# A change to a kernel

A Trainium2 kernel in raw Bass. Each change is traced through the code before it is run; then its result is given, and at the end why.

## The inputs

From the reference program:

~~~python
kernel_name = 'mk_xattn_ffn_d1_seqx_r2_5c1a54'
~~~

The reference program's inputs, by name, type and shape:

~~~text
x: float32 [2, 1024, 2048]
ctx_4096: float32 [2, 2048, 2048]
L0_xattn_x1_scale: float32 [1]
L0_xattn_x1_zp: float32 [1]
L0_xattn_x2_scale: float32 [1]
L0_xattn_x2_zp: float32 [1]
L0_ffn_w_gate: float32 [1024, 2048]
L0_ffn_s_wgate: float32 [1024]
L0_ffn_w_up: float32 [1024, 2048]
L0_ffn_s_wup: float32 [1024]
L0_ffn_w_down: float32 [2048, 1024]
L0_ffn_s_wdown: float32 [2048]
L0_ffn_inv_gate: float32 [2048]
L0_ffn_inv_up: float32 [2048]
L0_ffn_inv_inter: float32 [1024]
~~~

## The kernel

This version passes the check below. Parts that the changes do not touch are left out, as marked.

~~~python
import concourse.bass as bass
from concourse import mybir
from contextlib import ExitStack
EPS = 1e-5
QUANT_FLOOR = 1e-8
INV_QMAX = 1.0 / 127.0
LIMIT = 10.0
CENTRE = 128.0
EXPONENT = 0x7F800000
def build(nc, x, ctx_in, s1_in, z1_in, s2_in, z2_in, w_gate, sw_gate, w_up, sw_up, w_down, sw_down,
          inv_gate, inv_up, inv_inter, out):
    fp32, fp16, bf16 = mybir.dt.float32, mybir.dt.float16, mybir.dt.bfloat16
# ... lines 13 to 15 left out
    B, M, D = x.shape
    I = w_gate.shape[0]
    P = 128
    NT = B * M // P
    TB = NT // B
    KT = D // P
    KI = I // P
    CW = 512
    NCH = D // CW
    BLK = 4
    G1 = NT * NCH
    XR = 6
    CS = 5
    QUADS = B * NCH * 4
    LASTROW = NT // BLK * NCH - 1
# ... lines 31 to 33 left out
    x2_d = nc.dram_tensor("x2_scratch", (NT * P, D), fp32).ap()
    qi_d = nc.dram_tensor("qi_scratch", (NT * P, I), fp16).ap()
    rs_d = nc.dram_tensor("row_scales", (2 * I + D,), fp32).ap()
    with ExitStack() as stack:
        base = (nc.sbuf_base + 63) // 64 * 64
        KB = 1024
        def at(name, kb, shape, dt):
            return nc.alloc_sbuf_tensor_at(name, shape, dt, offset=base + int(kb * KB))
        def sem(name):
            return stack.enter_context(nc.semaphore(name))
        slots_c = at("ctx_slots", 0, [P, 8, KT, CW], fp16)
        slots_w = at("gate_up_slots", 0, [P, 8, KT, 2, CW // 2], fp16)
        slots_d = at("down_slots", 0, [P, 8, KI, 2, CW], fp16)
        X = at("x_tiles", 80, [P, XR, D], fp32)
        Z = 128
        cst = at("ctx_stage", Z, [P, 2, 4, CW], fp32)
        cst_more = [at("ctx_stage2", Z + 16, [P, 4, CW], fp32), at("ctx_stage3", 64, [P, 4, CW], fp32),
                    at("ctx_stage4", 72, [P, 4, CW], fp32)]
        wst = [at("w_stage0", Z + 16, [P, D], fp32), at("w_stage1", Z, [P, D], fp32)]
        whi = [at("w_hi0", Z + 24, [P, D], fp16), at("w_hi1", Z + 8, [P, D], fp16)]
        wlo = [at("w_lo0", Z + 12, [P, D], fp16), at("w_lo1", Z + 36, [P, D], fp16)]
# ... lines 55 to 61 stand in the diff
        swgu_b = at("gate_up_scales_b", Z, [P, 4, CW], fp32)
        gu = at("gate_and_up", Z + 8, [P, 2, CW], fp32)
        invi_b = at("inv_inter_b", Z + 12, [P, I], fp32)
        inter = at("inter_bf16", Z + 24, [P, I], bf16)
        qi8 = at("qi_i8", Z + 24, [P, I], i8)
        qi16 = at("qi_f16", Z + 26, [P, I], fp16)
        QT = [at("qT_even", Z + 28, [P, 2, KT, P], fp16), at("qT_odd", Z + 16, [P, 2, KT, P], fp16)]
        invu_b = at("inv_up_b", Z + 36, [P, D], fp32)
        invg_b = at("inv_gate_b", Z + 44, [P, D], fp32)
        bufB = at("xsu", Z + 52, [P, D], fp32)
        q8 = at("q_i8", Z + 60, [P, D], i8)
        bufA = at("x2_then_xsg", Z + 62, [P, D], fp32)
        hb = at("h_bf16", Z + 70, [P, D], bf16)
        q16 = at("q_f16", Z + 74, [P, D], fp16)
        tmp = at("down_tmp", Z, [P, 4, CW], fp32)
        qiT = at("qiT", Z + 36, [P, XR, KI, P], fp16)
        swd_b = at("down_scale_b", Z + 52, [P, NCH, CW], fp32)
        dst = [at("d_stage0", Z + 62, [P, I], fp32), at("d_stage1", Z + 70, [P, I], fp32)]
        dhi = [at("d_hi0", Z + 66, [P, I], fp16), at("d_hi1", Z + 74, [P, I], fp16)]
        dlo = [at("d_lo0", Z + 68, [P, I], fp16), at("d_lo1", Z + 76, [P, I], fp16)]
        djunk = [at("d_abs_junk0", Z + 66, [P, I], bf16), at("d_abs_junk1", Z + 74, [P, I], bf16)]
        ones = at("ones", Z + 78, [P, P], fp16)
        smalls = at("small_operands", Z + 78.25, [P, 384], fp32)
        assert base + (Z + 79.75) * KB <= nc.sbuf_usable_end
# ... lines 86 to 97 left out
        qp = small(4)
# ... lines 99 to 102 left out
        sw = small(2 * KI + KT)
# ... lines 104 to 108 left out
        ps = stack.enter_context(nc.psum_tensor("ps", [P, 8, CW], fp32))
        params_in, sw_in, setup = sem("params_in"), sem("sw_in"), sem("setup")
# ... lines 111 to 113 left out
        q1t_ready = [sem(f"q1t_ready{i}") for i in range(BLK)]
        x2_stored = [sem(f"x2_stored{i}") for i in range(BLK)]
        c_loaded = [sem(f"c_loaded{i}") for i in range(5)]
        c_quant, c_cast = sem("c_quant"), sem("c_cast")
        acc_step, acc_ready, colsum_done, colbias_ready = sem("acc_step"), sem("acc_ready"), sem("colsum_done"), sem("colbias_ready")
        pe_done, evac_done, xadj_done = sem("pe_done"), sem("evac_done"), sem("xadj_done")
        pool_chain, stats_ready = sem("pool_chain"), sem("stats_ready")
        w_loaded = [sem("w_loaded0"), sem("w_loaded1")]
        hi_moved = [sem("hi_moved0"), sem("hi_moved1")]
        lo_moved = [sem("lo_moved0"), sem("lo_moved1")]
        swa_ready = sem("swa_ready")
        wsum_ready, wsc_step, wsc_ready = sem("wsum_ready"), sem("wsc_step"), sem("wsc_ready")
        hi_ready, lo_ready = sem("hi_ready"), sem("lo_ready")
# ... lines 127 to 131 left out
        xs_ready = [sem("xsg_ready"), sem("xsu_ready")]
        q8_ready = [sem("qg8_ready"), sem("qu8_ready")]
        q16_ready = [sem("qg16_ready"), sem("qu16_ready")]
        qT_ready = [[sem(f"q{n}T_ready{s}") for s in range(2)] for n in "gu"]
        q_step, silu_ready, ev_step = sem("q_step"), sem("silu_ready"), sem("ev_step")
        qi8_ready, qi16_ready, qi_stored = sem("qi8_ready"), sem("qi16_ready"), sem("qi_stored")
        qiT_ready = [sem(f"qiT_ready{s}") for s in range(XR)]
        x2r_loaded = [sem(f"x2r_loaded{s}") for s in range(XR)]
# ... lines 140 to 146 stand in the diff
        chunk_of = [c + NCH * (m // TB) for m, c in groups]
# ... lines 148 to 164 stand in the diff
        jobs_until = [max(n for n, job in enumerate(jobs) if job[0] == k) + 1 for k in range(8)]
        NJ = 2 * KI
        def w_rows(n):
            part, t = jobs[n]
            if part >= 4:
                return w_down[((part - 4) * 4 + t) * P:((part - 4) * 4 + t + 1) * P, :]
# ... lines 171 to 177 stand in the diff
        FIRST = XR * NCH
        groups3 = [(g % XR, g // XR) for g in range(FIRST)]
        def halves(ap):
            return ap.rearrange("p (a b) -> p a b", a=2)
# ... lines 182 to 191 left out
        def _(sp):
            def load_x(m):
                if m >= XR:
                    sp.wait_ge(x2_stored[(m - XR) % BLK], 16 * ((m - XR) // BLK + 1))
                sp.dma_start(X[:, m % XR, :], x_f[m * P:(m + 1) * P, :]).then_inc(x_loaded[m % XR], 16)
            def transpose_x(m):
# ... lines 198 to 234 stand in the diff
                    sp.wait_ge(pe_done, free_at[slot])
                    if slot >= 5:
                        for m in ((10, 11) if slot == 7 else range(NT - BLK, NT)):
                            sp.wait_ge(x2_stored[m % BLK], 16 * (m // BLK + 1))
                    cols = slice(t % 2 * P, (t % 2 + 1) * P)
                    to = [slots_w[:, slot, :, hl, cols] for hl in range(2)]
                    hi, lo = whi[n % 2], wlo[LO_OF[n]]
                else:
                    slot = D_SLOT[k - 4]
# ... lines 244 to 255 stand in the diff
                sp.wait_ge(c_cast, QUADS)
                sp.wait_ge(x2_stored[0], 16)
                sp.dma_start(bufA[:, :], x2_d[0:P, :]).then_inc(x2_loaded, 16)
                sp.wait_ge(pe_done, last_group[11] + 1)
                sp.dma_start(invg_b[:, :], inv_gate.partition_broadcast(P)).then_inc(invg_in, 16)
            def load_invu_first():
                sp.wait_ge(xadj_done, G1)
                sp.dma_start(bufB[:, :], inv_up.partition_broadcast(P)).then_inc(invu_first, 16)
            def transpose_q(which, t, s):
# ... lines 265 to 269 left out
                sp.dma_start_transpose(QT[s][:, which, :, :], q16[:, :]).then_inc(qT_ready[which][s], 16)
            def load_x2(t):
                wait_apart(sp, q8_ready[0], t)
                sp.dma_start(bufA[:, :], x2_d[ds(t * P, P), :]).then_inc(x2_loaded, 16)
            def store_qi(t):
                wait_apart(sp, qi16_ready, t + 1)
# ... lines 276 to 296 stand in the diff
                move_w(n)
            transpose_q(0, 1, 1)
            for b in range(2):
                sp.wait_ge(lo_moved[b], 16 * KI)
            sp.dma_start(invu_b[:, :], inv_up.partition_broadcast(P)).then_inc(invu_in, 16)
            sp.dma_start(invi_b[:, :], inv_inter.partition_broadcast(P)).then_inc(invi_in, 16)
            load_x2(2)
            transpose_q(1, 1, 1)
            def position2(t, s):
                store_qi(t - 1)
                transpose_q(0, t + 1, 1 - s)
                if not isinstance(t, int) or t + 2 < NT:
                    load_x2(t + 2)
                transpose_q(1, t + 1, 1 - s)
            with sp.Fori(0, NT // 2 - 2) as p:
                position2(p * 2 + 1, 1)
# ... lines 313 to 320 stand in the diff
            def slot3(t):
                return t if t < XR else (t - XR) % 5
            def fetch_qi(t):
# ... lines 324 to 328 left out
            def store_out(t):
                q = slot3(t)
                sp.wait_ge(res_ready, FIRST - XR + t + 1 if t < XR else t * NCH + NCH)
                sp.dma_start(out_f[t * P:(t + 1) * P, :], X[:, q, :]).then_inc(out_stored[q], 16)
            sp.wait_ge(xs_ready[1], NT)
# ... lines 334 to 336 left out
            for n in range(NJ + 4, NJ + 7):
                move_w(n)
# ... lines 339 to 341 left out
            move_w(NJ + 7)
            for t in range(3, XR):
                fetch_x2(t)
            for n in range(NJ + 8, NJ + 10):
                move_w(n)
# ... lines 347 to 360 left out
        def _(act):
            act.preload_act_table(ACT.Silu)
            def load_quad(q):
                j, kq = q // 4, q % 4
                if before[q] is not None:
                    act.wait_ge(c_quant, before[q] + 1)
                act.dma_start(stages[stage_of[q]],
                              ctx_f[j // NCH, :, 4 * kq:4 * kq + 4, (j % NCH) * CW:(j % NCH + 1) * CW])\
                   .then_inc(c_loaded[stage_of[q]], 16)
            def cast_quad(q):
                j, kq = q // 4, q % 4
                act.wait_ge(c_quant, q + 1)
                for new in range(QUADS):
                    if before[new] == q:
                        load_quad(new)
                if j >= CS:
# ... lines 377 to 382 stand in the diff
                act.wait_ge(ln_ready, m + 1)
                act.wait_ge(x_loaded[m % XR], 16 * (m // XR + 1))
                if m >= 1:
                    act.wait_ge(xq_ready, m)
# ... lines 387 to 395 stand in the diff
                if j >= CS:
# ... lines 397 to 402 stand in the diff
                act.wait_ge(w_loaded[b], 16 * (n // 2 + 1))
                if n >= 2 and n not in (NJ, NJ + 1):
                    act.wait_ge(hi_moved[b], 16 * (n // 2))
                nc.scalar.activation(junk[:, :], stage[:, :], ACT.Abs, accum_out=wsum[:, b:b + 1]).then_inc(wsum_ready, 1)
            def split_hi(n):
                b = n % 2
                stage, hi = (wst[b], whi[b]) if n < NJ else (dst[b], dhi[b])
                act.wait_ge(wsc_ready, n + 1)
                nc.scalar.activation(hi[:, :], stage[:, :], ACT.Identity, bias=0.0,
                                     scale=wsc[:, b:b + 1]).then_inc(hi_ready, 1)
            def split_next(n):
# ... lines 414 to 419 stand in the diff
                    act.wait_ge(xs_ready[1], t)
                act.wait_ge(x2_loaded, t * 16 + 16)
                nc.scalar.activation(hb[:, :], bufA[:, :], ACT.Identity, bias=b2[:, s:s + 1],
                                     scale=a2[:, s:s + 1]).then_inc(hb_ready, 1)
            def cast_q(which, t, count, s):
                act.wait_ge(q8_ready[which], t + 1)
                if which == 1:
                    act.wait_ge(qT_ready[0][s], count)
                elif not isinstance(t, int) or t >= 1:
# ... lines 429 to 437 stand in the diff
                if g in colsum_at:
# ... lines 439 to 454 stand in the diff
            split_next(P1_JOBS + 2)
            cast_q(0, 1, 16, 1)
            for n in range(P1_JOBS + 3, NJ - 1):
                split_next(n)
            split_hi(NJ - 1)
            def silu(t, half):
                act.wait_ge(evac_done, t * 4 + (G1 + 2 * half + 1))
                nc.scalar.activation(gu[:, 0, :], gu[:, 0, :], ACT.Silu).then_inc(silu_ready, 1)
            def cast_qi(t):
# ... lines 464 to 466 left out
                nc.scalar.activation(qi16[:, :], qi8[:, :], ACT.Copy).then_inc(qi16_ready, 1)
# ... lines 468 to 479 left out
            cast_qi(0)
            position(1, 1, True, 16)
            with act.Fori(1, NT // 2 - 1) as p:
# ... lines 483 to 488 stand in the diff
            for n in range(NJ + 1, NJ + 6):
                split_next(n)
            silu(NT - 1, 1)
            split_next(NJ + 6)
            cast_qi(NT - 1)
            for n in range(NJ + 7, len(jobs)):
                split_next(n)
        @block.gpsimd
        def _(pool):
            steps = [0]
            def link(ins):
# ... lines 500 to 513 stand in the diff
                    pool.wait_ge(rs_stored, 16 * k)
                pool.dma_start(rs_d[k * CW:(k + 1) * CW].rearrange("(t p) -> p t", p=P), swa[:, 4 * k:4 * k + 4],
                               allow_slow_non_contiguous=True).then_inc(rs_stored, 16)
            def spread_scales(k):
                pool.wait_ge(rs_stored, 16 * (k + 1))
                if k < 4:
                    pool.wait_ge(lo_ready, NJ)
                    to = swgu_b[:, k, :]
                else:
                    pool.wait_ge(q8_ready[1], NT)
                    to = swd_b[:, k - 4, :]
                pool.dma_start(to, rs_d[k * CW:(k + 1) * CW].partition_broadcast(P)).then_inc(sw_b_in[k], 16)
# ... lines 526 to 535 left out
            def adjust(g):
                (m, c), j = groups[g], chunk_of[g]
# ... lines 538 to 543 left out
                pool.wait_ge(colbias_ready, j + 1)
                part = X[:, m % XR, c * CW:(c + 1) * CW]
                nc.gpsimd.tensor_tensor(part, part, colb[:, j % CS, :], ALU.add).then_inc(xadj_done, 1)
            pool.wait_ge(scalars_ready, 1)
            for m in range(BLK):
# ... lines 549 to 554 stand in the diff
            link(nc.gpsimd.tensor_scalar(ptmp[:, :], mv2[:, 1:2], EPS, None, ALU.add))
            link(nc.gpsimd.tensor_tensor(a2[:, 0:1], ptmp[:, :], nhalf[:, :], ALU.pow))
            pool.wait_ge(ln_ready, NT)
# ... lines 558 to 562 left out
            nc.gpsimd.tensor_tensor(bufA[:, :], hb[:, :], invg_b[:, :], ALU.mult).then_inc(xs_ready[0], 1)
            pool.wait_ge(invu_first, 16)
            nc.gpsimd.tensor_tensor(bufB[:, :], hb[:, :], bufB[:, :], ALU.mult).then_inc(xs_ready[1], 1)
            chain0 = steps[0]
            def smooth(t, s, between=None):
                first = (t - 1) * 3 + chain0
# ... lines 569 to 571 left out
                pool.wait_ge(pool_chain, first + 1)
                nc.gpsimd.tensor_tensor(a2[:, s:s + 1], ptmp, nhalf, ALU.pow).then_inc(pool_chain, 1)
                wait_apart(pool, pool_chain, first + 2)
                nc.gpsimd.tensor_scalar(pneg, a2[:, s:s + 1], -1.0, None, ALU.mult).then_inc(pool_chain, 1)
                wait_apart(pool, pool_chain, first + 3)
# ... lines 577 to 579 left out
                nc.gpsimd.tensor_tensor(bufA[:, :], hb[:, :], invg_b[:, :], ALU.mult).then_inc(xs_ready[0], 1)
                if between is not None:
                    between()
                pool.wait_ge(q8_ready[1], t)
                nc.gpsimd.tensor_tensor(bufB[:, :], hb[:, :], invu_b[:, :], ALU.mult).then_inc(xs_ready[1], 1)
# ... lines 585 to 594 left out
            def residual(g, q, c, buf, count):
                pool.wait_ge(evac_done, g + (2 * G1 + 1))
                pool.wait_ge(x2r_loaded[q], count)
                part = X[:, q, c * CW:(c + 1) * CW]
                nc.gpsimd.tensor_tensor(part, part, tmp[:, buf, :], ALU.add).then_inc(res_ready, 1)
# ... lines 600 to 613 left out
        def _(dve):
# ... lines 615 to 619 left out
            dve.wait_ge(params_in, 64)
# ... lines 621 to 630 left out
            def quant_quad(q):
                dve.wait_ge(c_loaded[stage_of[q]], quad_in(q))
                if q >= 1:
                    dve.wait_ge(c_cast, q)
                nc.vector.tensor_scalar(cu8[:, :, :], stages[stage_of[q]], is2[:, 0:1], qp[:, 3:4],
                                        ALU.mult, ALU.add).then_inc(c_quant, 1)
            def col_add(q):
                j, kq = q // 4, q % 4
                if kq == 0:
                    return
                dve.wait_ge(c_cast, q + 1)
                part = slots_c[:, j % CS, 4 * kq:4 * kq + 4, :]
                if kq == 1:
                    if j >= 1:
                        dve.wait_ge(colsum_done, j)
                    ins = nc.vector.tensor_tensor(acc[:, :, :], slots_c[:, j % CS, 0:4, :], part, ALU.add)
                else:
                    dve.wait_ge(acc_step, 2 * j + kq - 1)
                    ins = nc.vector.tensor_tensor(acc[:, :, :], acc[:, :, :], part, ALU.add)
                ins.then_inc(acc_ready if kq == 3 else acc_step, 1)
# ... lines 651 to 658 left out
            def ln1_stats(m):
                dve.wait_ge(x_loaded[m % XR], 16 * (m // XR + 1))
                row_stats(X[:, m % XR, :], mv1[:, 2 * m:2 * m + 2], m)
            def evacuate(g):
# ... lines 663 to 665 left out
                part = X[:, m % XR, c * CW:(c + 1) * CW]
                nc.vector.scalar_tensor_tensor(part, ps[:, g % 8, :], s12[:, 0:1], part,
                                               ALU.mult, ALU.add).then_inc(evac_done, 1)
            def split_scale(n):
                b, col = n % 2, 4 * jobs[n][0] + jobs[n][1]
                power = wsc[:, b:b + 1]
                dve.wait_ge(wsum_ready, n + 1)
                if n >= 2:
                    dve.wait_ge(lo_ready, n - 1)
                nc.vector.tensor_scalar(power, wsum[:, b:b + 1], 1e-30, None, ALU.max).then_inc(wsc_step, 1)
                dve.wait_ge(wsc_step, 3 * n + 1)
                nc.vector.tensor_scalar(power.bitcast(u32), power.bitcast(u32), EXPONENT, EXPONENT,
                                        ALU.bitwise_and, ALU.bitwise_xor).then_inc(wsc_step, 1)
                dve.wait_ge(wsc_step, 3 * n + 2)
                nc.vector.tensor_scalar(power, power, 8192.0, None, ALU.mult).then_inc(wsc_ready, 1)
                dve.wait_ge(wsc_ready, n + 1)
                if n >= 1:
                    dve.wait_ge(swa_ready, n)
                nc.vector.reciprocal(wisc[:, :], power).then_inc(wsc_step, 1)
                dve.wait_ge(wsc_step, 3 * n + 3)
                nc.vector.tensor_tensor(swa[:, col:col + 1], sw[:, col:col + 1], wisc[:, :], ALU.mult)\
                  .then_inc(swa_ready, 1)
            def split_lo(n):
                b = n % 2
                stage, hi, lo = (wst[b], whi[b], wlo[LO_OF[n]]) if n < NJ else (dst[b], dhi[b], dlo[b])
                dve.wait_ge(hi_ready, n + 1)
                if n < NJ:
                    if n == P1_JOBS + 1:
                        dve.wait_ge(pe_done, G1)
                    else:
                        old = [m for m in range(n) if LO_OF[m] == LO_OF[n]][-1:]
                        for m in old:
                            dve.wait_ge(lo_moved[m % 2], 16 * (m // 2 + 1))
                elif n >= NJ + 2:
                    dve.wait_ge(lo_moved[b], 16 * (n // 2))
                nc.vector.scalar_tensor_tensor(lo[:, :], stage[:, :], wsc[:, b:b + 1], hi[:, :],
                                               ALU.mult, ALU.subtract).then_inc(lo_ready, 1)
            def split_next(n):
                split_lo(n)
                if n + 1 < len(jobs):
                    split_scale(n + 1)
            def quantise(which, t, s, first):
                buf = (bufA, bufB)[which]
                scale = sgu[:, 2 * s + which:2 * s + which + 1]
                dve.wait_ge(xs_ready[which], t + 1)
                nc.vector.tensor_reduce(amax[:, :], buf[:, :], AX.X, ALU.max, apply_absolute_value=True)\
                  .then_inc(q_step, 1)
                dve.wait_ge(q_step, first + 1)
                if not isinstance(t, int) or t >= 2:
                    dve.wait_ge(evac_done, t * 4 + (G1 - 4))
                nc.vector.tensor_scalar(scale, amax[:, :], INV_QMAX, QUANT_FLOOR, ALU.mult, ALU.max).then_inc(q_step, 1)
                dve.wait_ge(q_step, first + 2)
                if which == 1:
                    dve.wait_ge(q8_ready[0], t + 1)
                elif isinstance(t, int) and t == 1:
                    dve.wait_ge(q8_ready[1], 1)
                elif not isinstance(t, int) or t >= 2:
                    dve.wait_ge(qi8_ready, t - 1)
                nc.vector.reciprocal(rq[:, :], scale).then_inc(q_step, 1)
                dve.wait_ge(q_step, first + 3)
                if which == 1:
                    dve.wait_ge(q16_ready[0], t + 1)
# ... lines 728 to 754 stand in the diff
                    quantise(0, 0, 0, 0)
                if g == 59:
                    quantise(1, 0, 0, 3)
# ... lines 758 to 760 left out
            def evac_gate(t, s, half):
                if half == 1:
                    dve.wait_ge(ev_step, t * STEPS + 2)
                elif not isinstance(t, int) or t >= 1:
# ... lines 765 to 768 left out
                nc.vector.scalar_tensor_tensor(gu[:, 0, :], ps[:, 4 * s + 2 * half, :], sgu[:, 2 * s:2 * s + 1],
                                               swgu_b[:, 2 * half, :], ALU.mult, ALU.mult)\
                  .then_inc(evac_done, 1)
            STEPS = 7
            def evac_up(t, s, half):
                first = t * STEPS + 2 * half
# ... lines 775 to 777 left out
                nc.vector.scalar_tensor_tensor(gu[:, 1, :], ps[:, 4 * s + 2 * half + 1, :], sgu[:, 2 * s + 1:2 * s + 2],
                                               swgu_b[:, 2 * half + 1, :], ALU.mult, ALU.mult)\
                  .then_inc(evac_done, 1)
                dve.wait_ge(evac_done, t * 4 + (G1 + 2 * half + 2))
                dve.wait_ge(silu_ready, t * 2 + (half + 1))
                nc.vector.tensor_tensor(gu[:, 0, :], gu[:, 0, :], gu[:, 1, :], ALU.mult).then_inc(ev_step, 1)
                dve.wait_ge(ev_step, first + 1)
# ... lines 785 to 788 left out
            def quant_inter(t, q_steps, q_readers):
                first = t * STEPS + 4
                dve.wait_ge(ev_step, first)
                dve.wait_ge(evac_done, t * 4 + (G1 + 4))
                both = gu[:, :, :].rearrange("p a b -> p (a b)")
                nc.vector.tensor_tensor(both, inter[:, :], invi_b[:, :], ALU.mult).then_inc(ev_step, 1)
                dve.wait_ge(ev_step, first + 1)
                nc.vector.tensor_reduce(amax[:, :], both, AX.X, ALU.max, apply_absolute_value=True).then_inc(ev_step, 1)
                dve.wait_ge(ev_step, first + 2)
                nc.vector.tensor_scalar(si_now, amax[:, :], INV_QMAX, QUANT_FLOOR, ALU.mult, ALU.max).then_inc(ev_step, 1)
                dve.wait_ge(ev_step, first + 3)
                dve.wait_ge(q8_ready[1], q_readers)
# ... lines 801 to 804 left out
            def position(t, s, ahead):
# ... lines 806 to 810 left out
                    quantise(0, t + 1, 1 - s, t * 7 + 6)
                evac_gate(t, s, 1)
                if ahead:
# ... lines 814 to 820 stand in the diff
            quantise(0, 1, 1, 6)
            for n in range(P1_JOBS + 2, NJ - 1):
                split_next(n)
            split_lo(NJ - 1)
            for b in range(2):
                dve.wait_ge(hi_moved[b], 16 * KI)
# ... lines 827 to 834 left out
            with dve.Fori(1, NT // 2 - 1) as p:
# ... lines 836 to 838 left out
            split_scale(NJ)
            split_next(NJ)
            evac_gate(NT - 1, 1, 0)
            for n in range(NJ + 1, NJ + 3):
                split_next(n)
            evac_up(NT - 1, 1, 0)
            for n in range(NJ + 3, NJ + 6):
# ... lines 846 to 850 left out
            def down(g, t, c, buf, bank):
# ... lines 852 to 854 left out
                nc.vector.scalar_tensor_tensor(tmp[:, buf, :], ps[:, bank, :],
                                               si[:, ds(t, 1)], swd_b[:, c, :], ALU.mult, ALU.mult).then_inc(evac_done, 1)
            for g in range(FIRST):
# ... lines 858 to 861 left out
                if g < 9:
                    split_next(NJ + 7 + g)
            with dve.Fori(0, 2) as p:
                for i in range(5):
                    for c in range(NCH):
                        down(p * (5 * NCH) + ((XR + i) * NCH + c), p * 5 + (XR + i), c, c, 4 * (i % 2) + c)
        @block.tensor
        def _(pe):
            def group1(bank, qslot, slot):
                for k in range(KT):
                    last = nc.tensor.matmul(ps[:, ds(bank, 1), :], q1T[:, qslot, k, :],
                                            slots_c[:, ds(slot, 1), k, :], start=(k == 0), stop=(k == KT - 1))
                last.then_inc(pe_done, 1)
            def colsum(chunk, bank):
                pe.wait_ge(acc_ready, chunk + 1)
                for q in range(4):
# ... lines 878 to 935 stand in the diff
                for b in range(2):
                    pe.wait_ge(hi_moved[b], 8 * jobs_until[k])
                    pe.wait_ge(lo_moved[b], 8 * jobs_until[k])
            with pe.Fori(0, NT // 2) as p:
                for s in range(2):
                    t = p * 2 + s
                    for part in range(4):
                        which, weights = part % 2, pair(part)
                        part_ready(part)
                        pe.wait_ge(qT_ready[which][s], p * 16 + 16)
                        pe.wait_ge(evac_done, t * 4 + (G1 - 8 + part + 1))
                        for k in range(KT):
                            for hl in range(2):
                                last = nc.tensor.matmul(halves(ps[:, 4 * s + part, :]), QT[s][:, which, k, :],
# ... lines 950 to 952 left out
            def group3(bank, q, c):
                for k in range(KI):
                    for hl in range(2):
                        last = nc.tensor.matmul(ps[:, bank, :], qiT[:, q, k, :], slots_d[:, D_SLOT[c], k, hl, :],
                                                start=(k == 0 and hl == 0), stop=(k == KI - 1 and hl == 1))
                last.then_inc(pe_done, 1)
            for g in range(FIRST):
# ... lines 960 to 964 left out
                pe.wait_ge(evac_done, 2 * G1 + g - 7)
                group3(g % 8, m, c)
            with pe.Fori(0, 2) as p:
                for i in range(5):
                    pe.wait_ge(qiT_ready[i], p * 16 + 32)
                    for c in range(NCH):
                        pe.wait_ge(evac_done, p * (5 * NCH) + (2 * G1 + (XR + i) * NCH + c - 3))
# ... lines 972 to 975 left out
def kernel(**inputs):
# ... lines 977 to 982 left out
    for name in _INS:
        a = _np.ascontiguousarray(inputs[name])
        arrays[f"in_{name}"] = a
        args.append(nc.dram_tensor(f"in_{name}", a.shape, _mybir.dt.from_np(a.dtype), kind="ExternalInput").ap())
# ... lines 987 to 990 left out
~~~

## The check

Each version is built for the chip and then run in the instruction-level simulator with its race detector on. The run must end, and the outputs must be finite and agree with the reference within bounds. A version can fail by a data race, a semaphore race, a deadlock, NaN or inf, wrong values, a read of memory that it has not written, or a refusal by the build. The simulator fills memory that was never written with NaN and refuses most reads of bytes that still belong to an earlier tile.

## Change 1, to the kernel above

~~~diff
--- before.py
+++ after.py
@@ -55,7 +55,7 @@
         wjunk = [at("w_abs_junk0", Z + 24, [P, D], bf16), at("w_abs_junk1", Z + 8, [P, D], bf16)]
         q1T = at("q1T", Z + 28, [P, XR, KT, P], fp16)
         colb = at("col_bias", Z + 52, [P, CS, CW], fp32)
-        xq = at("x_q16", Z + 62, [P, D], fp16)
+        xq = [at("x_q16_even", Z + 62, [P, D], fp16), at("x_q16_odd", Z + 74, [P, D], fp16)]
         xi8 = at("x_i8", Z + 66, [P, D], i8)
         acc = at("ctx_colacc", Z + 68, [P, 4, CW], fp16)
         cu8 = at("ctx_u8", Z + 72, [P, 4, CW], u8)
@@ -140,7 +140,7 @@
         res_ready = sem("res_ready")
         out_stored = [sem(f"out_stored{s}") for s in range(XR)]
         groups = [(g % BLK, g // BLK) for g in range(16)]
-        groups += [(BLK + g // NCH, g % NCH) for g in range(16)]
+        groups += [(BLK + g // 8 * 2 + g % 2, g % 8 // 2) for g in range(16)]
         groups += [(2 * BLK + g % BLK, g // BLK) for g in range(16)]
         groups += [(3 * BLK + g // 4 * 2 + g % 2, g % 4 // 2) for g in range(8)]
         groups += [(3 * BLK + g % BLK, 2 + g // BLK) for g in range(8)]
@@ -148,17 +148,18 @@
         last_group = {m: max(g for g in range(G1) if groups[g][0] == m) for m in range(NT)}
         chunk_end = [max(g for g in range(G1) if chunk_of[g] == j) + 1 for j in range(B * NCH)]
         quad_at = {}
-        for j, at_groups in ((1, (0, 1, 2, 3)), (2, (4, 5, 6, 7)), (3, (8, 9, 10, 11)), (4, (16, 18, 20, 22)),
-                             (5, (29, 30, 31, 32)), (6, (33, 34, 35, 36)), (7, (37, 38, 39, 40))):
+        for j, at_groups in ((1, (0, 1, 2, 3)), (2, (4, 5, 6, 7)), (3, (8, 9, 10, 11)), (4, (14, 15, 16, 17)),
+                             (5, (26, 28, 29, 30)), (6, (31, 32, 33, 34)), (7, (35, 36, 37, 38))):
             for i, g in enumerate(at_groups):
                 quad_at[g] = 4 * j + i
+        last_add_at = {0: 0, 4: 1, 8: 2, 12: 3, 18: 4, 31: 5, 35: 6, 39: 7}
         stage_of = [q % 5 if q < 16 else q % 3 for q in range(QUADS)]
         before = [max([p for p in range(q) if stage_of[p] == stage_of[q]], default=None) for q in range(QUADS)]
         stages = [cst[:, 0, :, :], cst[:, 1, :, :]] + [stage[:, :, :] for stage in cst_more]
         def quad_in(q):
             return 16 * sum(stage_of[p] == stage_of[q] for p in range(q + 1))
-        colsum_at = {0: 0, 4: 1, 8: 2, 12: 3, 24: 4, 33: 5, 37: 6, 41: 7}
-        ln_at = {8: 4, 9: 5, 16: 6, 18: 7, 20: 8, 22: 9, 25: 10, 28: 11, 32: 12, 36: 13, 47: 14, 48: 15}
+        colsum_at = {0: 0, 4: 1, 8: 2, 12: 3, 21: 4, 32: 5, 36: 6, 40: 7}
+        ln_at = {12: 4, 13: 5, 18: 6, 19: 7, 21: 8, 22: 9, 25: 10, 27: 11, 39: 12, 40: 13, 48: 14, 49: 15}
         PAIR = [(4, 7), (0, 3), (1, 2), (5, 6)]
         jobs = [(1, 2), (1, 3), (0, 2), (0, 3), (0, 0), (0, 1), (1, 0), (1, 1)]
         jobs += [(k, t) for k in range(2, 8) for t in range(4)]
@@ -171,7 +172,7 @@
             return (w_gate, w_up)[part % 2][(part // 2 * 4 + t) * P:(part // 2 * 4 + t + 1) * P, :]
         free_at = {3: chunk_end[3], 7: last_group[11] + 1, 4: chunk_end[4], 0: chunk_end[5], 1: chunk_end[6],
                    2: chunk_end[7], 5: G1, 6: G1}
-        job_at = {43: 0, 45: 1, 48: 2, 50: 3, 52: 4, 54: 5, 56: 6, 58: 7, 60: 8, 62: 9}
+        job_at = {42: 0, 44: 1, 46: 2, 47: 3, 50: 4, 52: 5, 55: 6, 57: 7, 60: 8, 62: 9}
         P1_JOBS = len(job_at)
         LO_OF = [1 if n % 2 and n > P1_JOBS else 0 for n in range(NJ)]
         D_SLOT, D_FREE = [4, 0, 3, 1], [1, 2, 2, 3]
@@ -198,37 +199,20 @@
                 sp.wait_ge(xq_ready, m + 1)
                 if m >= XR:
                     sp.wait_ge(pe_done, last_group[m - XR] + 1)
-                sp.dma_start_transpose(q1T[:, m % XR, :, :], xq[:, :]).then_inc(q1t_ready[m % BLK], 16)
+                sp.dma_start_transpose(q1T[:, m % XR, :, :], xq[m % 2][:, :]).then_inc(q1t_ready[m % BLK], 16)
             def store_x2(m):
                 sp.wait_ge(evac_done, last_group[m] + 1)
                 sp.dma_start(x2_d[m * P:(m + 1) * P, :], X[:, m % XR, :]).then_inc(x2_stored[m % BLK], 16)
+            load_x(0)
             sp.dma_start(qp[:, 0:1], s1_in.partition_broadcast(P)).then_inc(params_in, 16)
             sp.dma_start(qp[:, 1:2], z1_in.partition_broadcast(P)).then_inc(params_in, 16)
-            sp.dma_start(qp[:, 2:3], s2_in.partition_broadcast(P)).then_inc(params_in, 16)
-            sp.dma_start(qp[:, 3:4], z2_in.partition_broadcast(P)).then_inc(params_in, 16)
-            for m in range(BLK):
+            for m in range(1, BLK):
                 load_x(m)
             for m in range(BLK):
                 transpose_x(m)
             for m in range(BLK, XR):
                 load_x(m)
-            def load_w(n):
-                if n >= NJ:
-                    stage, s = dst[n % 2], n - NJ
-                    if s < 2:
-                        sp.wait_ge(xs_ready[1], NT)
-                        sp.wait_ge(q8_ready[0], NT)
-                        sp.wait_ge(qT_ready[1][1], 16 * (NT // 2))
-                    else:
-                        sp.wait_ge(lo_ready, n - 1)
-                else:
-                    stage = wst[n % 2]
-                    if n >= 2:
-                        sp.wait_ge(lo_ready, n - 1)
-                    else:
-                        sp.wait_ge(c_quant, QUADS)
-                sp.dma_start(stage[:, :], w_rows(n)).then_inc(w_loaded[n % 2], 16)
-            def move_w(n):
+            def move_w(n, parts=(0, 1)):
                 k, t = jobs[n]
                 if n < NJ:
                     slot = PAIR[k][t // 2]
@@ -244,12 +228,12 @@
                     sp.wait_ge(pe_done, 2 * G1 - 4 + D_FREE[k - 4])
                     to = [slots_d[:, slot, :, hl, t * P:(t + 1) * P] for hl in range(2)]
                     hi, lo = dhi[n % 2], dlo[n % 2]
-                sp.wait_ge(hi_ready, n + 1)
-                sp.dma_start_transpose(to[0], hi[:, :]).then_inc(hi_moved[n % 2], 16)
-                sp.wait_ge(lo_ready, n + 1)
-                if n + 2 < len(jobs) and n + 2 != NJ and n + 2 != NJ + 1:
-                    load_w(n + 2)
-                sp.dma_start_transpose(to[1], lo[:, :]).then_inc(lo_moved[n % 2], 16)
+                if 0 in parts:
+                    sp.wait_ge(hi_ready, n + 1)
+                    sp.dma_start_transpose(to[0], hi[:, :]).then_inc(hi_moved[n % 2], 16)
+                if 1 in parts:
+                    sp.wait_ge(lo_ready, n + 1)
+                    sp.dma_start_transpose(to[1], lo[:, :]).then_inc(lo_moved[n % 2], 16)
             def load_x2_first():
                 sp.wait_ge(q1t_ready[(NT - 1) % BLK], 16 * (NT // BLK))
                 sp.wait_ge(colsum_done, B * NCH)
@@ -276,21 +260,20 @@
                 sp.dma_start(qi_d[ds(t * P, P), :], qi16[:, :]).then_inc(qi_stored, 16)
             events = []
             for m in range(NT):
-                events.append((last_group[m] + 0.1, store_x2, (m,)))
+                events.append((last_group[m] + 1.3, store_x2, (m,)))
                 if m + XR < NT:
-                    events.append((last_group[m] + 0.2, load_x, (m + XR,)))
+                    events.append((last_group[m] + 2.8, load_x, (m + XR,)))
             for g, m in ln_at.items():
-                events.append((g + 1.3, transpose_x, (m,)))
-            for n in range(2):
-                events.append((41 + n, load_w, (n,)))
+                events.append((g + 2.3, transpose_x, (m,)))
             for g, n in job_at.items():
                 slot = PAIR[jobs[n][0]][jobs[n][1] // 2]
-                events.append((max(g + 1.5, free_at[slot] + 0.5 + n * 0.01), move_w, (n,)))
-            events.append((50.9, load_x2_first, ()))
+                events.append((max(g + 1.7, free_at[slot] + (1.5 if slot == 7 else 0) + n * 0.01), move_w, (n, (0,))))
+                events.append((max(g + 2.5, free_at[slot] + (1.5 if slot == 7 else 0) + n * 0.01), move_w, (n, (1,))))
+            events.append((51.8, load_x2_first, ()))
             events.append((52.4, load_invu_first, ()))
-            events.append((60.3, load_x2, (1,)))
-            events.append((61.3, transpose_q, (0, 0, 0)))
-            events.append((62.6, transpose_q, (1, 0, 0)))
+            events.append((60.2, load_x2, (1,)))
+            events.append((61.1, transpose_q, (0, 0, 0)))
+            events.append((63.0, transpose_q, (1, 0, 0)))
             for _, what, which in sorted(events, key=lambda e: e[0]):
                 what(*which)
             for n in range(P1_JOBS, NJ):
@@ -313,8 +296,6 @@
                 position2(p * 2 + 2, 0)
             position2(NT - 3, 1)
             position2(NT - 2, 0)
-            load_w(NJ)
-            load_w(NJ + 1)
             store_qi(NT - 2)
             for n in range(NJ, NJ + 4):
                 move_w(n)
@@ -377,6 +358,8 @@
                     act.wait_ge(pe_done, chunk_end[j - CS])
                 nc.scalar.activation(slots_c[:, j % CS, 4 * kq:4 * kq + 4, :], cu8[:, :, :], ACT.Copy,
                                      bias=-CENTRE).then_inc(c_cast, 1)
+            act.dma_start(qp[:, 2:3], s2_in.partition_broadcast(P)).then_inc(params_in, 16)
+            act.dma_start(qp[:, 3:4], z2_in.partition_broadcast(P)).then_inc(params_in, 16)
             for q in range(5):
                 load_quad(q)
             def quantise_x(m):
@@ -387,9 +370,9 @@
                 nc.scalar.activation(xi8[:, :], X[:, m % XR, :], ACT.Identity, bias=b1[:, m:m + 1],
                                      scale=a1[:, m:m + 1]).then_inc(x_quantised, 1)
                 act.wait_ge(x_quantised, m + 1)
-                if m >= 1:
-                    act.wait_ge(q1t_ready[(m - 1) % BLK], 16 * ((m - 1) // BLK + 1))
-                nc.scalar.activation(xq[:, :], xi8[:, :], ACT.Copy,
+                if m >= 2:
+                    act.wait_ge(q1t_ready[(m - 2) % BLK], 16 * ((m - 2) // BLK + 1))
+                nc.scalar.activation(xq[m % 2][:, :], xi8[:, :], ACT.Copy,
                                      accum_out=rowsum[:, m:m + 1]).then_inc(xq_ready, 1)
             def col_bias(j, g):
                 act.wait_ge(colsum_done, j + 1)
@@ -397,6 +380,17 @@
                     act.wait_ge(xadj_done, chunk_end[j - CS])
                 nc.scalar.activation(colb[:, j % CS, :], ps[:, (g + 3) % 8, :], ACT.Identity, bias=0.0,
                                      scale=cbs[:, 0:1]).then_inc(colbias_ready, 1)
+            def load_w(n):
+                if n == NJ or n == NJ + 1:
+                    act.wait_ge(xs_ready[1], NT)
+                    act.wait_ge(q8_ready[0], NT)
+                    act.wait_ge(qT_ready[1][1], 16 * (NT // 2))
+                elif n >= 2:
+                    act.wait_ge(lo_ready, n - 1)
+                else:
+                    act.wait_ge(c_quant, QUADS)
+                stage = (wst if n < NJ else dst)[n % 2]
+                act.dma_start(stage[:, :], w_rows(n)).then_inc(w_loaded[n % 2], 16)
             def split_abs(n):
                 b = n % 2
                 stage, junk = (wst[b], wjunk[b]) if n < NJ else (dst[b], djunk[b])
@@ -414,6 +408,8 @@
                 split_hi(n)
                 if n + 1 < len(jobs):
                     split_abs(n + 1)
+                if n + 2 < len(jobs) and n + 2 not in (NJ, NJ + 1):
+                    load_w(n + 2)
             def h_bf16(t, s):
                 act.wait_ge(ln_ready, t + (NT + 1))
                 if not isinstance(t, int) or t >= 1:
@@ -429,9 +425,14 @@
                     act.wait_ge(qT_ready[1][1 - s], count)
                 nc.scalar.activation(q16[:, :], q8[:, :], ACT.Copy).then_inc(q16_ready[which], 1)
             act.wait_ge(scalars_ready, 1)
-            for q in range(4):
-                cast_quad(q)
-                quantise_x(q)
+            quantise_x(0)
+            cast_quad(0)
+            cast_quad(1)
+            quantise_x(1)
+            cast_quad(2)
+            cast_quad(3)
+            quantise_x(2)
+            quantise_x(3)
             for g in range(G1):
                 if g in quad_at:
                     cast_quad(quad_at[g])
@@ -439,16 +440,19 @@
                     col_bias(colsum_at[g], g)
                 if g in ln_at:
                     quantise_x(ln_at[g])
+                if g == 40:
+                    load_w(0)
+                    load_w(1)
+                if g == 41:
+                    split_abs(0)
                 if g in job_at:
-                    split_abs(job_at[g])
-                    split_hi(job_at[g])
+                    split_next(job_at[g])
                 if g == 54:
                     h_bf16(0, 0)
                 if g == 58:
                     cast_q(0, 0, 16, 0)
                 if g == 61:
                     cast_q(1, 0, 16, 0)
-            split_abs(P1_JOBS)
             split_next(P1_JOBS)
             h_bf16(1, 1)
             split_next(P1_JOBS + 1)
@@ -483,6 +487,8 @@
                 for s in range(2):
                     position(p * 2 + s, s, True, p * 16 + 16)
             position(NT - 2, 0, True, 16 * (NT // 2))
+            load_w(NJ)
+            load_w(NJ + 1)
             split_abs(NJ)
             split_next(NJ)
             silu(NT - 1, 0)
@@ -500,14 +506,15 @@
                 steps[0] += 1
                 ins.then_inc(pool_chain, 1)
                 pool.wait_ge(pool_chain, steps[0])
-            for k in range(4):
-                part = (sw_gate, sw_up)[k % 2][k // 2 * CW:(k // 2 + 1) * CW]
-                pool.dma_start(sw[:, 4 * k:4 * k + 4], part.rearrange("(t p) -> p t", p=P),
-                               allow_slow_non_contiguous=True).then_inc(sw_in, 16)
-            pool.dma_start(sw[:, 2 * KI:], sw_down.rearrange("(t p) -> p t", p=P),
-                           allow_slow_non_contiguous=True).then_inc(sw_in, 16)
             nc.gpsimd.memset(ones[:, :], 1.0).then_inc(const_ready, 1)
             link(nc.gpsimd.memset(nhalf[:, :], -0.5))
+            def load_scales():
+                for k in range(4):
+                    part = (sw_gate, sw_up)[k % 2][k // 2 * CW:(k // 2 + 1) * CW]
+                    pool.dma_start(sw[:, 4 * k:4 * k + 4], part.rearrange("(t p) -> p t", p=P),
+                                   allow_slow_non_contiguous=True).then_inc(sw_in, 16)
+                pool.dma_start(sw[:, 2 * KI:], sw_down.rearrange("(t p) -> p t", p=P),
+                               allow_slow_non_contiguous=True).then_inc(sw_in, 16)
             def store_scales(k):
                 pool.wait_ge(swa_ready, jobs_until[k])
                 if k:
@@ -549,6 +556,8 @@
                 ln1_scalars(m)
             for g in range(G1):
                 adjust(g)
+                if g == BLK * NCH:
+                    load_scales()
                 if g in ln_at:
                     ln1_scalars(ln_at[g])
             pool.wait_ge(mv_ready, NT + 1)
@@ -728,27 +737,32 @@
                 elif not isinstance(t, int) or t >= 1:
                     dve.wait_ge(q16_ready[1], t)
                 nc.vector.tensor_scalar(q8[:, :], buf[:, :], rq[:, 0:1], None, ALU.mult).then_inc(q8_ready[which], 1)
-            for q in range(4):
-                ln1_stats(q)
-                quant_quad(q)
-                if q:
-                    col_add(q - 1)
-            dve.wait_ge(sw_in, 16 * 5)
+            ln1_stats(0)
+            quant_quad(0)
+            quant_quad(1)
+            ln1_stats(1)
+            quant_quad(2)
+            col_add(1)
+            quant_quad(3)
+            col_add(2)
+            ln1_stats(2)
+            ln1_stats(3)
             for g in range(G1):
                 if g in quad_at:
                     quant_quad(quad_at[g])
                     if quad_at[g] % 4:
                         col_add(quad_at[g] - 1)
-                if g in colsum_at:
-                    col_add(colsum_at[g] * 4 + 3)
+                if g in last_add_at:
+                    col_add(last_add_at[g] * 4 + 3)
                 evacuate(g)
                 if g in ln_at:
                     ln1_stats(ln_at[g])
-                if g - 1 in job_at:
-                    split_lo(job_at[g - 1])
+                if g == 41:
+                    dve.wait_ge(sw_in, 16 * 5)
+                    split_scale(0)
                 if g in job_at:
-                    split_scale(job_at[g])
-                if g == 52:
+                    split_next(job_at[g])
+                if g == 53:
                     dve.wait_ge(x2_loaded, 16)
                     row_stats(bufA, mv2[:, 0:2], NT)
                 if g == 57:
@@ -814,7 +828,6 @@
                     quantise(1, t + 1, 1 - s, t * 7 + 9)
                 evac_up(t, s, 1)
                 quant_inter(t, t * 7 + (13 if ahead else 7), t + (2 if ahead else 1))
-            split_scale(P1_JOBS)
             split_next(P1_JOBS)
             ln2_stats(1, 1)
             split_next(P1_JOBS + 1)
@@ -878,58 +891,46 @@
                     last = nc.tensor.matmul(ps[:, ds(bank, 1), :], ones[:, :], acc[:, q, :],
                                             start=(q == 0), stop=(q == 3))
                 last.then_inc(colsum_done, 1)
-            def row(r, blk, chunk, colsum_behind=None):
+            def row(r, blk, chunk, summed=None):
                 bank = (r % 2) * 4
-                next_bank = ((r + 1) % 2) * 4 if colsum_behind == 1 else None
                 pe.wait_ge(c_cast, chunk * 4 + 4)
-                if blk == 2:
-                    pe.wait_ge(colbias_ready, chunk + 1)
                 for mi in range(BLK):
                     m = blk * BLK + mi
-                    if mi == 3 and colsum_behind == 0:
-                        pe.wait_ge(colbias_ready, chunk + 1)
+                    if mi == 3 and summed is not None:
+                        pe.wait_ge(colbias_ready, summed + 1)
                     if not isinstance(r, int) or r >= 2:
                         pe.wait_ge(evac_done, r * 4 + (mi - 7))
                     pe.wait_ge(q1t_ready[mi], blk * 16 + 16)
                     group1(bank + mi, m % XR, chunk % CS)
-                    if mi == 0 and colsum_behind == 0:
+                    if mi == 0 and summed is not None:
                         if not isinstance(r, int) or r >= 2:
                             pe.wait_ge(evac_done, r * 4 - 4)
-                        colsum(chunk, bank + 3)
-                    if mi == 1 and colsum_behind == 1:
-                        pe.wait_ge(evac_done, r * 4 - 3)
-                        colsum(chunk + 1, next_bank)
+                        colsum(summed, bank + 3)
+            def two_tiles(first, m, chunk, bank):
+                for i in range(2):
+                    pe.wait_ge(evac_done, first + (i - 7))
+                    pe.wait_ge(q1t_ready[(m + i) % BLK], 16 * (m // BLK) + 16)
+                    group1(bank + i, (m + i) % XR, chunk % CS)
             pe.wait_ge(const_ready, 1)
             row(0, 0, 0, 0)
-            row(1, 0, 1, 0)
+            row(1, 0, 1, 1)
             with pe.Fori(2, NCH) as r:
-                row(r, 0, r, 0)
-            for mi in range(BLK):
-                m, first = BLK + mi, BLK * NCH + mi * NCH
-                def tile_group(c):
-                    pe.wait_ge(q1t_ready[mi], 32)
-                    pe.wait_ge(evac_done, c + (first - 7))
-                    group1(c + 4 * (mi % 2), m % XR, c)
-                if mi == 2:
-                    tile_group(0)
-                    pe.wait_ge(evac_done, first - 4)
-                    colsum(NCH, 3)
-                    with pe.Fori(1, NCH - 1) as c:
-                        tile_group(c)
-                    pe.wait_ge(colbias_ready, NCH + 1)
-                    tile_group(NCH - 1)
-                else:
-                    with pe.Fori(0, NCH) as c:
-                        tile_group(c)
+                row(r, 0, r, r)
+            with pe.Fori(0, 2) as c:
+                two_tiles(c * 2 + 4 * BLK, BLK, c, c * 2)
+            two_tiles(20, BLK, 2, 4)
+            pe.wait_ge(evac_done, 17)
+            colsum(NCH, 0)
+            two_tiles(22, BLK, 3, 6)
+            pe.wait_ge(colbias_ready, NCH + 1)
+            with pe.Fori(0, NCH) as c:
+                two_tiles(c * 2 + 6 * BLK, BLK + 2, c, c * 2)
             with pe.Fori(2 * NCH, 3 * NCH - 1) as r:
-                row(r, 2, r - NCH, 1)
+                row(r, 2, r - NCH, r - (NCH - 1))
             row(3 * NCH - 1, 2, 2 * NCH - 1)
             for two in range(2):
                 with pe.Fori(0, 2) as c:
-                    for i in range(2):
-                        pe.wait_ge(evac_done, c * 2 + (3 * BLK * NCH + 4 * two + i - 7))
-                        pe.wait_ge(q1t_ready[2 * two + i], 64)
-                        group1(c * 2 + (4 * two + i), (3 * BLK + 2 * two + i) % XR, (c + NCH) % CS)
+                    two_tiles(c * 2 + (12 + two) * BLK, 3 * BLK + 2 * two, c + NCH, c * 2 + 4 * two)
             with pe.Fori(3 * NCH + 2, 4 * NCH) as r:
                 row(r, 3, r - 2 * NCH)
             def part_ready(k):
~~~

### Trace

1. Hunks in order.
- `xq` becomes two buffers: `Z+62` (even m) and `Z+74` (odd m).
- `groups` 16..31 walk tiles in pairs. `quad_at`, `last_add_at`, `colsum_at`, `ln_at` and `job_at` are retimed.
- SP: `transpose_x` reads `xq[m % 2]`. `load_x(0)` goes first, and two parameter loads move to ACT. `load_w` leaves SP, `move_w` gets `parts`, and event times change.
- ACT: `quantise_x` waits on the transpose of m-2, `load_w` is issued here, and `split_next` is used per job. The prologue is reordered.
- Pool: `load_scales` is issued after `adjust(16)`.
- DVE: prologue order, `last_add_at`, the later `sw_in` wait, and `split_next` per job.
- PE: `row(..., summed)`, `two_tiles`, colsum banks.

2. Sizes. X slots are 8 KiB, so D=2048, NCH=4, KT=16, NT=16, TB=8, G1=64. Even xq covers Z+62..66, `xi8` 66..68, `acc` 68..72, `cu8` 72..74, odd xq 74..78, and `ones` starts at Z+78. Nothing live in the first phase overlaps. Later tenants are `bufA` (Z+62..70) over even xq, and `q16` (Z+74..78) over odd xq.

3. PE groups 16..31. Index k=0..15 gives m=4+k//8*2+k%2, c=k%8//2. `two_tiles(c*2 + 16, 4, c, c*2)` covers 16..19 in banks 0..3. Group 20/21 uses banks 4,5, and `colsum(NCH, 0)` follows `wait_ge(evac_done, 17)`, so group 16 has left bank 0. ACT's `col_bias(4, 21)` reads bank (21+3)%8=0. Group 24 reuses bank 0 after `colbias_ready` 5. This closes.

4. Rows 8, 9, 10 sum chunks 5, 6, 7 in banks 3, 7, 3. ACT reads (32+3)%8=3, (36+3)%8=7, (40+3)%8=3. The `r * 4 - 4` wait covers the bank's former group. Groups 48..55 land in banks 0..3 and 4..7, matching `g % 8`. This closes.

5. Colsum progress. Quads 16..19 are cast at 14..17, and `last_add_at[18]` supplies acc_ready 5. Quads 20..23 go at 26, 28, 29, 30, the last add at 31, and the colsum follows group 32. Quad 20 waits for pe_done 26 (chunk 0 ends at group 25), which PE reaches without ACT's iteration 26. Chunk 7: last add at 39, colsum behind group 40. No cycle.

6. Prologue. DVE does stats 0, quads 0 and 1, stats 1, quads 2 and 3; ACT does x0, casts 0 and 1, x1, casts 2 and 3. Quad 2 needs c_cast 2 and x1 needs only stats 1. `col_add(1)` needs c_cast 2 and `col_add(2)` acc_step 1. params_in still totals 64. This closes.

7. Tile loads. New `last_group`: 0..3 at 12..15, 4..7 at 22, 23, 30, 31, 8..11 at 44..47, 12..15 at 60..63. `load_x(10)` is at 24.8 and its stats at 25; tile 12 loads at 32.8 for stats at 39; tile 14 at 46.8 for 48. Events before these ask for no later DVE iteration.

8. Weight jobs: does DVE block on a move that SP reaches too late? At g=47 `split_lo(3)` waits for job 2's lo move, event 49.52. Earlier SP events need at most evac_done 48, which `evacuate(47)` has given. At g=52 `split_lo(5)` waits for job 4's move at 54.04 (pe_done 54). Before it `load_invu_first` waits for xadj_done 64. All tiles are quantised by g=49 and biases are ready by g=40, but lines 538 to 543 of `adjust` are left out, so this closes only as far as printed. Jobs 8 and 9: DVE at 62 waits for event 62.5, with store 13 needing evac_done 62, available. No cycle found.

9. `load_w` on ACT: `wst` overlies context stages, and `wait_ge(c_quant, QUADS)` orders the first two. Load n waits for lo_ready n-1, after abs, hi and lo of n-2. `split_abs(n)` writes junk over `whi`, read by `split_lo(n-2)`; w_loaded carries that lo_ready, and hi_moved covers the transpose. For NJ and NJ+1 the three waits moved along. This closes.

10. `load_scales`: `sw` is first read in `split_scale(0)` at g=41, right after `dve.wait_ge(sw_in, 16 * 5)`. This closes.

11. `q1t_ready` reuse: can transposes m and m+4 be in flight together? `quantise_x(m+2)` waits for transpose m, and transpose m+4 needs xq_ready m+5, later. No semaphore race.

12. Next tenants of the xq pair. Odd: `q16` is first written by `cast_q(0, 0, ...)`, behind the bufA load, which follows `wait_ge(q1t_ready[3], 64)`, i.e. tile 15's transpose. Tile 13's was awaited by `quantise_x(15)`. This closes.

13. Even: the last reader of Z+62..66 is `transpose_x(14)`, signalling `q1t_ready[2]` to 64. The next writer is `sp.dma_start(bufA[:, :], x2_d[0:P, :])`. Its waits are `q1t_ready[(NT - 1) % BLK]` = q1t_ready[3] at 64, colsum_done 8, c_cast 32 and x2_stored[0] at 16. Does one of them imply transpose 14 finished? With a single buffer, `quantise_x(15)` waited for tile 14, so tile 15's completion implied it. Now it waits for `q1t_ready[(15-2)%4]`, tile 13. Colsum 8 comes behind group 40 and c_cast 32 at g=38, while tile 14 is first multiplied at group 52.

14. Another SP wait before event 51.8? Job moves 0..3 reach at most pe_done 48. Job 4 is at 54.04. x2_stored waits concern earlier tiles. None reaches q1t_ready[2]=64.

15. Does the shared SP queue order them? The Trainium skill's DMA page says completion is not FIFO per issuing engine and that the author's ordering is the completion semaphore. It also says a later descriptor's completion on the same SDMA engine means the earlier one has finished reading, so two equal-shaped transposes may seldom collide on silicon. No semaphore wait expresses it, though. The kernel elsewhere waits on every parity, such as `for b in range(2): sp.wait_ge(lo_moved[b], 16 * KI)` and each x2_stored in `range(NT - BLK, NT)`. The overlap of `bufA` with `x_q16_even` is left unordered.

16. Weighing: banks, counts, weight stages and event order hold as printed. The fault is tile 14's transpose reading `x_q16_even` while `load_x2_first` may overwrite it through `bufA`. The missing semaphore path exists on every schedule; only a detector that grants same-queue order would let it by. A data race is forecast.

Verdict before the run: it fails with a data race (chance of passing: 27 in 100).

### Result

The version passed the check.

## Why change 1 passed

A near version failed with a data race:

~~~text
PsumBankConflict: PSUM bank conflict (core 0): DVE READ(ps) and the earlier PE WRITE(ps) both use PSUM bank 3, partitions 0-31, and nothing orders them: the earlier instruction is PE instruction #370 and engine DVE is only synchronized with PE instructions through #336.
Prior Instruction I-4353 :  PE Matmult out=[dt.float32@ps_set+1536:[[4096, 128], [1, 512]]] in=[dt.float16@ctx_colacc_70_set+512:[[2048, 128], [1, 512]], dt.float16@ones_98_set:[[128, 128], [1, 128]]] start_tensor_calc=False stop_tensor_calc=False tile_size=(128, 128) tile_position=(0, 0) 
[cut]
~~~

From that version to this one:

~~~diff
--- before.py
+++ after.py
@@ -919,8 +919,7 @@
             with pe.Fori(0, 2) as c:
                 two_tiles(c * 2 + 4 * BLK, BLK, c, c * 2)
-            pe.wait_ge(evac_done, 13)
             two_tiles(20, BLK, 2, 4)
-            pe.wait_ge(evac_done, 16)
-            colsum(NCH, 3)
+            pe.wait_ge(evac_done, 17)
+            colsum(NCH, 0)
             two_tiles(22, BLK, 3, 6)
             pe.wait_ge(colbias_ready, NCH + 1)
~~~

The place that could most easily break is the chunk 4 column sum, squeezed between the pairs of groups 16 to 31. Groups 16 to 19 fill banks 0 to 3, groups 20 and 21 banks 4 and 5. `pe.wait_ge(evac_done, 17)` means group 16 has been evacuated, so `colsum(NCH, 0)` writes a free bank. ACT's `col_bias(4, 21)` reads `ps[:, (g + 3) % 8, :]`, bank (21+3)%8 = 0, and `pe.wait_ge(colbias_ready, NCH + 1)` holds group 24 off that bank.

The near version issued `colsum(NCH, 3)` after `pe.wait_ge(evac_done, 16)`. That count covers groups 0 to 15 only, while bank 3 holds group 19 until evac_done is 20. The message names a PE write whose input is `ctx_colacc` against a DVE read of `ps` in bank 3. The DVE read is likely `evacuate(19)`. The sum would also have stood in bank 3 while ACT read bank 0. In the kernel before the change, bank 3 was safe because `pe.wait_ge(evac_done, first - 4)` with first = 24 waited for 20.

The rule is that PE may write a bank and quadrant only after its last reader is done. It comes from the message and from the Trainium skill's PSUM page, which says that two engines on one bank and quadrant at once collide.

On a chip. No chip run of this version is shown, and a pass in the simulator leaves that open.

The trace in hindsight. Step 15 went wrong, and the forecast in step 16 rested on it; steps 13 and 14 list the waits correctly. It quoted the sentence that closes its own suspicion, then set it aside because "No semaphore wait expresses it". The hazard is a write after a read: `bufA` overwrites bytes that tile 14's transpose reads. The DMA page says that when a later descriptor completes on a queue of one SDMA engine, the earlier one has finished reading. Transposes 14 and 15 both go out from SP, in that order, with the same shape, so they likely use the same engines. `sp.wait_ge(q1t_ready[(NT - 1) % BLK], 16 * (NT // BLK))` waits for tile 15's full count, which covers tile 14's read. The `lo_moved` and `x2_stored` waits offered as a contrast also guard pending reads, of `wlo` and of `X`, so they show how the kernel writes such waits elsewhere, not that every parity must be waited for here. What the detector grants for this pair is not shown by any message.

Step 3 reached the bank that the near version got wrong and closed it with the right lines and numbers.

To carry over. When a sum is moved among pipelined PSUM groups, work out which group last used its bank, compare the evacuation count waited for, and check that the reader computes the same bank. When a buffer is doubled, separate a pending read from a pending write before calling a same-queue DMA order missing.
